# A change to a kernel

A Trainium2 kernel in raw Bass. Each change is traced through the code before it is run; then its result is given, and at the end why.

## The inputs

From the reference program:

~~~python
kernel_name = 'mk_decoder_preln_d1_seqx_r8_5ca915'
~~~

The reference program's inputs, by name, type and shape:

~~~text
x: float32 [8, 256, 128]
ctx_1024: float32 [8, 256, 128]
L0_attn_latent_queries: float32 [1, 64, 16, 8]
L0_attn_W_k: float32 [128, 128]
L0_attn_W_v: float32 [128, 128]
L0_attn_W_g: float32 [1024, 128]
L0_attn_W_p: float32 [128, 128]
L0_xattn_igate_kernel: float32 [384, 4]
L0_xattn_igate_bias: float32 [4]
L0_xattn_fgate_kernel: float32 [384, 4]
L0_xattn_fgate_bias: float32 [4]
L0_xattn_rms_scale: float32 [32]
L0_ffn_gate_w: float32 [8, 128]
L0_ffn_we_gate: float32 [8, 128, 128]
L0_ffn_we_up: float32 [8, 128, 128]
L0_ffn_we_down: float32 [8, 128, 128]
L0_ffn_ws_gate: float32 [256, 128]
L0_ffn_ws_up: float32 [256, 128]
L0_ffn_ws_down: float32 [128, 256]
~~~

## The kernel

This version passes the check below. Parts that the changes do not touch are left out, as marked.

~~~python
from contextlib import ExitStack
import numpy as np
import concourse.bass as bass
from concourse import mybir
ALU = mybir.AluOpType
ACT = mybir.ActivationFunctionType
AX_X = mybir.AxisListType.X
F32 = mybir.dt.float32
BF16 = mybir.dt.bfloat16
U32 = mybir.dt.uint32
B, T, C = 8, 256, 128
P = 128
TT = T // P
NT = B * TT
H, L, D = 16, 64, 8
HP = H // 2
NH, HD = 4, 32
BH = B * NH
E, I = 8, 128
NSH = 2
CAP = 640
BLK = 4
NB = NT // BLK
WV = 2 * D + 1
VCOLS = (HP - 1) * TT * WV + P
# ... lines 26 to 33 stand in the diff
    inv = (np.float32(1.0) / np.float32(10000.0) ** (np.arange(0, D, 2, dtype=np.float32) / np.float32(D))).astype(np.float32)
    ang = pos[None, :] * inv[(np.arange(C) % D) // 2][:, None]
    sign = np.where(np.arange(C) % 2 == 0, -1.0, 1.0).astype(np.float32)[:, None]
    latent = np.where(np.arange(L)[None, :] <= (np.arange(P) % L)[:, None], 0.0, NEG)
    i = np.arange(P)
    return {
        "ident": np.eye(P, dtype=np.float32),
        "rope_cos": np.cos(ang).astype(np.float32),
        "rope_sin": (np.sin(ang) * sign).astype(np.float32),
        "latent_mask": np.tile(latent, (1, 8)).astype(np.float32),
# ... lines 44 to 47 left out
class Chain:
    def __init__(self, eng, sem):
        self.eng, self.sem, self.total, self.base, self.k = eng, sem, 0, 0, 0
    def loop(self, t, per):
        self.total += self.k
        self.base, self.per, self.k = self.total + t * per, per, 0
# ... lines 54 to 57 left out
    def count(self, ins):
        self.k += 1
        ins.then_inc(self.sem, 1)
    def wait(self):
        self.eng.wait_ge(self.sem, self.base + self.k)
    def step(self, ins):
        self.count(ins)
        self.wait()
def decoder_layer(nc, a, out):
    scale = 1.0 / float(np.sqrt(D))
    qk_scale = 1.0 / float(np.sqrt(HD))
    with ExitStack() as ctx:
        def sb(name, shape, dt=F32):
            return ctx.enter_context(nc.sbuf_tensor(name, shape, dt))
        def pb(name, shape):
            return ctx.enter_context(nc.psum_tensor(name, shape, F32))
        def sem(name):
            return ctx.enter_context(nc.semaphore(name))
# ... lines 76 to 78 left out
        ctxT = sb("ctxT_s", [C, B * T])
        wk, wkr, wv, wp = (sb(n, [C, C]) for n in ("wk", "wkr", "wv", "wp"))
        wg = sb("wg", [C, H * L])
        qblk = sb("qblk_s", [C, HP, P])
        we_g, we_u, we_d = (sb(n, [P, E + NSH, P]) for n in ("we_g_s", "we_u_s", "we_d_s"))
        gate_w = sb("gate_w_s", [C, 96])
        kq, kk, kv = (sb(n, [C, B, 2 * BH]) for n in ("kq_s", "kk_s", "kv_s"))
        gate_bias = sb("gate_bias_s", [2 * BH, 1])
        rms = sb("rms_s", [P, TT, C])
        ident, ident_b = sb("ident_s", [P, P]), sb("ident_b", [P, P], BF16)
        cos, sin = sb("cos", [C, P]), sb("sin", [C, P])
        latent_mask, latent_mask_b = sb("latent_mask_s", [P, 512]), sb("latent_mask_b", [P, 512], BF16)
        causal, causal_b = sb("causal_s", [P, P]), sb("causal_b", [P, P], BF16)
        before, before_b = sb("before_s", [P, P]), sb("before_b", [P, P], BF16)
# ... lines 93 to 103 stand in the diff
        vaug = sb("vaug", [P, VCOLS])
        s_max, s_sub, prob, pT = sb("s_max", [P, 16]), sb("s_sub", [P, 1024]), sb("prob", [P, 1024]), sb("pT", [P, 1024])
        g_max, g_sub, g_exp = sb("g_max", [P, TT, H]), sb("g_sub", [P, TT, 1024]), sb("g_exp", [P, TT, 1024])
        eT = sb("eT", [P, HP, T])
        a_rden, a_n0, a_n1 = sb("a_rden", [P, HP, TT]), sb("a_n0", [P, HP, D]), sb("a_n1", [P, HP, D])
        lat = sb("lat", [P, HP, 32])
        wu, wnT = sb("wu", [P, 2, T]), sb("wnT", [C, T])
        w_rden, wn = sb("w_rden", [P, NH * HP]), sb("wn", [P, TT, C])
        krow, gr = sb("krow", [2 * BH, T]), sb("gr", [2 * BH, T])
# ... lines 113 to 127 left out
        top8, idx8, idxf = sb("top8", [P, NT, 8]), sb("idx8", [P, NT, 8], U32), sb("idxf", [P, 2, NT])
        wsum, wrec, w2 = sb("wsum", [P, NT]), sb("wrec", [P, NT]), sb("w2", [P, 2, NT])
        oh0, oh1, ohb = sb("oh0", [P, E, NT]), sb("oh1", [P, E, NT]), sb("ohb", [P, E, NT], BF16)
        carry, tot, pre, pos = (sb(n, [P, E, NT]) for n in ("carry", "tot", "pre", "pos"))
        ow0, ow1, ow, comb = (sb(n, [P, E, NT]) for n in ("ow0", "ow1", "ow", "comb"))
        act_warm = sb("act_warm", [P, 1])
        si = [sb(f"si{i}", [P, BLK * P]) for i in range(2)]
        hh = [sb(f"hh{i}", [P, BLK * P]) for i in range(2)]
        yw = [sb(f"yw{i}", [P, BLK, C]) for i in range(2)]
# ... lines 137 to 143 stand in the diff
        dve_own, act_own, pool_own = sem("dve_own"), sem("act_own"), sem("pool_own")
        krow_mm, krow_a = sem("krow_mm"), sem("krow_a")
        kv_mm, g_mm, s_mm, pt_mm, at_mm, et_mm = (sem(n) for n in ("kv_mm", "g_mm", "s_mm", "pt_mm", "at_mm", "et_mm"))
        wt_mm, wtr_mm, wn_mm, pr_mm, xn_mm, q_mm = (sem(n) for n in ("wt_mm", "wtr_mm", "wn_mm", "pr_mm", "xn_mm", "q_mm"))
# ... lines 148 to 157 stand in the diff
        lg_mm, lsub_v, lexp_a, ohb_v, cnt_mm, comb_v = (sem(n) for n in ("lg_mm", "lsub_v", "lexp_a", "ohb_v", "cnt_mm", "comb_v"))
        gu_mm, si_a, hh_v, dn_mm, yw_v, acc_p, fin_v = (sem(n) for n in ("gu_mm", "si_a", "hh_v", "dn_mm", "yw_v", "acc_p", "fin_v"))
        block = ctx.enter_context(nc.Block())
        x_dram = a["x"].rearrange("b (n p) d -> p (b n) d", p=P)
# ... lines 162 to 168 stand in the diff
        toks = lambda b: bass.ds(b * T, T)
# ... lines 170 to 180 stand in the diff
                sp.dma_start(dst[:], a[src]).then_inc(exp_ld, 16)
            def load_kv(b, par):
                for h in range(NH):
                    rows = slice(HD * h, HD * h + HD)
                    sp.dma_start(kTm[par][rows, h, :], a["ctxT"][rows, toks(b)]).then_inc(kv_ld[par], 16)
                sp.dma_start(vv[par][:], ctx_dram[b]).then_inc(kv_ld[par], 16)
            sp.wait_ge(const_p, 2)
            load_kv(0, 0)
            load_kv(1, 1)
            with sp.Fori(0, B // 2 - 1) as i:
                for par in range(2):
                    sp.wait_ge(pv_mm, 2 * i + par + 1)
                    load_kv(2 * i + par + 2, par)
            with sp.Fori(0, NB) as k:
                sp.wait_ge(fin_v, k + 1)
                sp.dma_start(out_dram[:, bass.ds(k * BLK, BLK), :], x[:, bass.ds(k * BLK, BLK), :]).then_inc(out_st, 16)
            sp.wait_ge(out_st, 16 * NB)
        @block.gpsimd
# ... lines 199 to 204 stand in the diff
            pool.memset(kTm[1][:], 0.0).then_inc(const_p, 1)
# ... lines 206 to 239 stand in the diff
            def sum_experts(k, first):
                for e in range(1, E):
                    pool.wait_ge(yw_v, k * E + e + 1)
                    if e > 1:
                        pool.wait_ge(acc_p, k * (E - 1) + e - 1)
                    elif not first:
                        pool.wait_ge(fin_v, k)
                    pool.tensor_tensor(acc[:], acc[:] if e > 1 else yw[0][:], yw[e % 2][:], ALU.add).then_inc(acc_p, 1)
            sum_experts(0, True)
            with pool.Fori(1, NB) as k:
                sum_experts(k, False)
# ... lines 251 to 259 stand in the diff
                    act.wait_ge(et_mm, 2 * b + n - 1)
                act.activation(g_exp[:, n, :], g_sub[:, n, :], ACT.Exp, scale=scale).then_inc(ge_a, 1)
            def copy_xnT(b):
# ... lines 263 to 288 stand in the diff
                if front:
                    act.wait_ge(pt_mm, t + 1)
# ... lines 291 to 307 stand in the diff
            own.step(act.activation(f_abs[f, :], gr[f, :], ACT.Abs))
            own.step(act.activation(f_exp[f, :], f_abs[f, :], ACT.Exp, scale=-1.0))
            act.activation(f_log[f, :], f_exp[f, :], ACT.Ln, bias=1.0).then_inc(flog_a, 1)
            act.wait_ge(m_v, 1)
            act.activation(em[:], m_row[:], ACT.Exp, scale=-1.0).then_inc(em_a, 1)
            act.wait_ge(rowT_v, 1)
            def mix_step(t, front=True, mid=True, tail=True):
                def decays(h):
                    act.wait_ge(d_mm, 4 * t + h + 1)
                    if mid or h >= 2:
                        act.wait_ge(c_v, 4 * t + h - 1)
                    d = halves(ps0, h)
                    g0 = rowT[:, 0, 0, bass.ds(t * NH + h, 1)]
                    g1 = rowT[:, 0, 1, bass.ds(t * NH + h, 1)]
                    act.activation(decay[:, h % 2, 0:T], d[:, 0:T], ACT.Exp, bias=g0).then_inc(d_a, 1)
                    act.activation(decay[:, h % 2, T:T + P], d[:, T:T + P], ACT.Exp, bias=g1).then_inc(d_a, 1)
                if front:
                    decays(0)
                    decays(1)
                if mid:
                    act.wait_ge(pv_mm, t)
                    if tail:
                        act.wait_ge(ht_mm, t - 1)
                    act.copy(hs[:], ps2[:, 0:T])
                    act.copy(ss[:], ps2[:, 512:512 + T]).then_inc(hs_a, 1)
                if front:
                    decays(2)
                if mid:
                    act.wait_ge(ht_mm, t)
# ... lines 337 to 342 stand in the diff
                    act.wait_ge(x3_mm, t - 1)
# ... lines 344 to 350 stand in the diff
            act.wait_ge(lsub_v, 1)
            act.activation(lexp[:], lsub[:], ACT.Exp).then_inc(lexp_a, 1)
            act.wait_ge(lexp_a, 1)
            act.activation(act_warm[:], lexp[:, 0, 0:1], ACT.Silu)
            def silus(k, first):
                for j in range(E + NSH):
                    n = k * (E + NSH) + j
                    act.wait_ge(gu_mm, n + 1)
                    if not first or j >= 2:
                        act.wait_ge(hh_v, n - 1)
                    act.activation(si[j % 2][:], halves(ps0, j), ACT.Silu).then_inc(si_a, 1)
# ... lines 362 to 365 left out
        def _(dve):
            own = Chain(dve, dve_own)
            tt = dve.tensor_tensor
            def stats(b, bn):
                for n in range(TT):
                    own.count(dve.bn_stats(bn[:, n, :], x[:, b * TT + n, :]))
            def moments(bn, mv, done):
                for n in range(TT):
                    ins = dve.bn_aggr(mv[:, n, :], bn[:, n, :])
# ... lines 375 to 388 stand in the diff
            own.step(dve.memset(lat[:], 0.0))
            for h2 in range(2):
                own.step(dve.memset(lat[64 * h2:64 * h2 + 64, :, 2 * D + h2:2 * D + h2 + 1], 1.0))
            own.step(dve.memset(vaug[:], 0.0))
            va = vaug[:, 0:HP * TT * WV].rearrange("q (p n j) -> q p n j", p=HP, n=TT)
            for n in range(TT):
                own.step(dve.memset(va[64 * n:64 * n + 64, :, n, 2 * D:WV], 1.0))
            own.step(dve.memset(zeros[:], 0.0))
            own.step(dve.memset(ones_f[:], 1.0))
# ... lines 398 to 416 stand in the diff
                    dve.wait_ge(used, used_count)
                v = ps[:].rearrange("p (g l) -> p g l", g=n_groups)
                own.step(dve.tensor_reduce(mx, v, AX_X, ALU.max))
                tt(dst.rearrange("p (g l) -> p g l", g=n_groups), v, mx.unsqueeze(2).to_broadcast([P, n_groups, L]),
                   ALU.subtract).then_inc(done, 1)
            def step(t, front=True, nxt=True, tail=True):
                first = not tail
                if nxt:
                    stats(t + 1, bn1)
                if front:
                    dve.wait_ge(kv_mm, t + 1)
                    if not first:
# ... lines 429 to 451 stand in the diff
                    own.step(dve.reciprocal(w_rden[:].rearrange("p (g h) -> p g h", h=2), w[:, :, 2 * D:2 * D + 2]))
                    tt(wn[:].rearrange("p n (g h d) -> p (n g) h d", h=2, d=D),
                       w[:, :, 0:2 * D].rearrange("p g (h d) -> p g h d", h=2),
                       w_rden[:].rearrange("p (g h) -> p g h", h=2).unsqueeze(3).to_broadcast([P, TT * HP, 2, D]),
                       ALU.mult).then_inc(wn_v, 1)
                if front:
                    subtract_max(ps2, H, g_max[:, 1, :], g_sub[:, 1, :], g_mm, 2 * t + 2,
                                 None if first else ge_a, 2 * t, gsub_v)
                if tail:
                    dve.wait_ge(pr_mm, t)
                    tt(x[:, tiles(t - 1), :], x[:, tiles(t - 1), :], ps4[:, 0:T].rearrange("p (n c) -> p n c", n=TT),
# ... lines 463 to 468 stand in the diff
                if front:
                    dve.wait_ge(at_mm, t + 1)
                    av = ps1[:].rearrange("q (p w) -> q p w", p=HP)
                    den = av[:, :, 0:TT * WV].rearrange("q p (n j) -> q p n j", n=TT)[:, :, :, 2 * D]
                    own.step(dve.reciprocal(a_rden[:], den))
                    for h2 in range(2):
                        r = slice(64 * h2, 64 * h2 + 64)
                        for n, dst in enumerate((a_n0, a_n1)):
# ... lines 477 to 482 stand in the diff
                                stats(t - 1, bn2)
                    if tail:
                        moments(bn2, mv2, var2_v)
# ... lines 486 to 499 stand in the diff
            dve.wait_ge(gates_mm, 1)
            dve.wait_ge(krow_a, 1)
            tt(gr[:], ps3[0:2 * BH, 0:T], krow[:], ALU.add).then_inc(gr_v, 1)
            dve.wait_ge(gr_v, 1)
            own.step(dve.tensor_scalar(f_min[f, :], gr[f, :], 0.0, None, ALU.min))
            dve.wait_ge(flog_a, 1)
            own.step(tt(logf[:], f_min[f, :], f_log[f, :], ALU.subtract))
            own.step(dve.tensor_tensor_scan(cs[:], logf[:], zeros[:], 0.0, ALU.add, ALU.add))
            tt(gi[:], gr[0:BH, :], cs[:], ALU.subtract).then_inc(gi_v, 1)
            dve.wait_ge(gi_v, 1)
            own.step(dve.tensor_tensor_scan(top[:], gi[:], gi[:], -3.0e38, ALU.max, ALU.max))
            tt(m_row[:], cs[:], top[:], ALU.add).then_inc(m_v, 1)
# ... lines 512 to 518 left out
            dve.tensor_copy(neg3[2 * BH:3 * BH, :], neg_r2[:]).then_inc(neg3_v, 1)
            dve.wait_ge(rowT_mm, 1)
            dve.tensor_copy(rowT[:].rearrange("p a n r -> p (a n r)"), ps4[:, 0:4 * BH]).then_inc(rowT_v, 1)
            dve.wait_ge(rowT_v, 1)
            def mix_step(t, par, front=True, mid=True, tail=True):
                def weigh(h):
# ... lines 525 to 528 left out
                    dve.scalar_tensor_tensor(out=cc[par][:, h, :], in0=halves(ps1, h)[:, 0:384], scalar=qk_scale,
                                             in1=decay[:, h % 2, :], op0=ALU.mult, op1=ALU.mult).then_inc(c_v, 1)
                if tail:
                    dve.wait_ge(y2_p, t - 1)
                    tt(x[:, tiles(t - 2), :], x[:, tiles(t - 2), :], y2[:], ALU.add).then_inc(x2_v, 1)
                    dve.wait_ge(x2_v, t - 1)
                if front:
                    weigh(0)
# ... lines 537 to 542 stand in the diff
                    moments(bn3, mv3, var3_v)
                if front:
                    weigh(2)
                if mid:
                    dve.wait_ge(ht_mm, t)
                    sums = ps3[:, 0:T].rearrange("p (n h d) -> p n h d", n=TT, h=NH)[:, :, :, 0]
                    tt(n4[:], sums, rowT[:, 1, :, bass.ds((t - 1) * NH, NH)], ALU.max).then_inc(n4_v, 1)
                    dve.wait_ge(n4_v, t)
                    own.step(dve.tensor_scalar(n4e[:], n4[:], RMS_EPS, None, ALU.add))
# ... lines 552 to 555 left out
                    dve.scalar_tensor_tensor(out=v4[:], in0=s4[:], scalar=1.0 / HD, in1=r4s[:],
                                             op0=ALU.mult, op1=ALU.mult).then_inc(var4_v, 1)
                if front:
                    weigh(3)
                if mid:
                    dve.wait_ge(rs4_p, t)
                    own.step(tt(f4[:], r4[:], rs4[:], ALU.mult))
                    if tail:
                        dve.wait_ge(y2_p, t - 1)
# ... lines 565 to 576 stand in the diff
            mix_step(2, 0)
            with dve.Fori(1, B // 2 - 0 - 1) as i:
                own.loop(i - 1, 2 * MIX_DVE_STEPS)
                mix_step(2 * i + 1, 1)
                mix_step(2 * i + 2, 0)
            own.end(B // 2 - 2)
            mix_step(B - 1, 1)
            mix_step(B, 0, front=False)
            mix_step(B + 1, 1, front=False, mid=False)
# ... lines 586 to 589 left out
            tt(lsub[:], lg, bc(lmax[:]), ALU.subtract).then_inc(lsub_v, 1)
# ... lines 591 to 597 left out
            dve.wait_ge(exp_ld, 16 * len(exp_loads))
# ... lines 599 to 609 left out
            tt(ohb[:], oh0[:], oh1[:], ALU.add).then_inc(ohb_v, 1)
# ... lines 611 to 616 left out
            dve.scalar_tensor_tensor(out=comb[:], in0=pos[:], scalar=float(CAP), in1=ow[:],
                                     op0=ALU.is_lt, op1=ALU.mult).then_inc(comb_v, 1)
            dve.wait_ge(comb_v, 1)
            def experts(k, first):
                def hidden(j):
# ... lines 622 to 625 left out
                    tt(hh[j % 2][:], halves(ps1, j), si[j % 2][:], ALU.mult).then_inc(hh_v, 1)
                def weighted(e):
# ... lines 628 to 630 left out
                    tt(yw[e % 2][:], halves(ps2, e).rearrange("p (n c) -> p n c", n=BLK),
                       comb[:, e, bass.ds(k * BLK, BLK)].unsqueeze(2).to_broadcast([P, BLK, C]), ALU.mult).then_inc(yw_v, 1)
# ... lines 633 to 638 left out
                own.step(tt(fin[:], xb, ps3[:].rearrange("p (n c) -> p n c", n=BLK), ALU.add))
                dve.wait_ge(acc_p, (k + 1) * (E - 1))
                tt(xb, fin[:], acc[:], ALU.add).then_inc(fin_v, 1)
            experts(0, True)
            with dve.Fori(1, NB) as k:
                own.loop(k - 1, 1)
                experts(k, False)
            own.end(NB - 1)
# ... lines 647 to 667 stand in the diff
                    if not first:
                        pe.wait_ge(eT_a, 2 * t - 1 + n)
                    for j in range(2):
                        ins = mm(ps[:, 512 * j:512 * j + 512], xnT[:, n * P:(n + 1) * P], wg[:, 512 * j:512 * j + 512],
                                 start=True, stop=True)
                    ins.then_inc(g_mm, 1)
                if front:
                    pe.wait_ge(xnT_a, t + 1)
                    mm(ps3[:, 0:P], wk[:], xkT[:], start=True, stop=True)
                    mm(ps3[:, P:2 * P], wkr[:], xkT[:], start=True, stop=True)
                    mm(ps3[:, 2 * P:3 * P], xkT[:], wv[:], start=True, stop=True).then_inc(kv_mm, 1)
                    gates(0, ps0)
                if tail:
                    pe.wait_ge(eT_a, 2 * t)
                    pe.wait_ge(lat_v, t)
                    if q:
                        pe.wait_ge(x1_v, t - 1)
                    for p in range(HP):
                        r = 32 * (p % 4)
                        ins = mm(ps4[r:r + 32, T * (p // 4):T * (p // 4) + T], lat[:, p, :], eT[:, p, :],
                                 start=True, stop=True)
# ... lines 689 to 694 stand in the diff
                        bank = ps1[:, 512 * half:512 * half + 512]
                        mm(bank, ident_b[:], latent_mask_b[:], start=True, stop=True)
                        for j in range(4):
                            ins = mm(bank[:, P * j:P * j + P], qblk[:, 4 * half + j, :], kT[:], start=False, stop=True,
# ... lines 699 to 738 stand in the diff
                        ins = pe.transpose(ps[:, p * P:(p + 1) * P], g_exp[:, n, p * P:(p + 1) * P], ident[:])
# ... lines 740 to 751 stand in the diff
            with pe.Fori(2, B - 1) as t:
# ... lines 753 to 758 stand in the diff
                ins = mm(ps3[0:2 * BH, 0:T], kq[:, b, :], qT[:, b * T:(b + 1) * T], start=(b == 0), stop=(b == B - 1))
            ins.then_inc(gates_mm, 1)
            pe.wait_ge(gi_v, 1)
            pe.wait_ge(em_a, 1)
            for i, src in enumerate((gi, em)):
                for n in range(TT):
                    o = (TT * i + n) * BH
                    ins = pe.transpose(ps4[:, o:o + BH], src[:, n * P:(n + 1) * P], ident[0:BH, 0:BH])
            ins.then_inc(rowT_mm, 1)
            pe.wait_ge(neg3_v, 1)
            pe.wait_ge(rowT_v, 1)
            def mix_step(t, par, front=True, mid=True, tail=True):
                def scores(h):
# ... lines 772 to 778 left out
                    mm(d[:, T:T + P], ident_b[:], causal_b[:], start=False, stop=True, skip_group_check=True).then_inc(d_mm, 1)
# ... lines 780 to 784 left out
                if front:
                    pe.wait_ge(kv_ld[par], KV_LOADS * 16 * ((t - par) // 2 + 1) if isinstance(t, int) else kv_count[0])
                    scores(0)
                    scores(1)
                if mid:
                    pe.wait_ge(c_v, 4 * t)
                    if tail:
                        pe.wait_ge(x3_a, t - 2) if x3_guard(t) else None
# ... lines 793 to 805 left out
                if mid:
# ... lines 807 to 810 left out
                    for src, ps in ((hs, ps4), (ss, ps3)):
                        for n in range(TT):
                            ins = pe.transpose(ps[:, n * P:(n + 1) * P], src[:, n * P:(n + 1) * P], ident[:])
                    ins.then_inc(ht_mm, 1)
# ... lines 815 to 821 stand in the diff
                        pe.wait_ge(x3_a, t - 2)
                    for n in range(TT):
                        ins = pe.transpose(ps2[:, n * P:(n + 1) * P], xn3[:, n, :], ident[:])
                    ins.then_inc(x3_mm, 1)
            x3_guard = lambda t: not isinstance(t, int) or t > 2
            kv_count = [0]
            mix_step(0, 0, mid=False, tail=False)
            mix_step(1, 1, tail=False)
# ... lines 830 to 838 left out
            pe.wait_ge(exp_ld, 16 * len(exp_loads))
# ... lines 840 to 848 left out
            mm(ps3[:, P:2 * P], ones_b[:], ohf, start=True, stop=True).then_inc(cnt_mm, 1)
            def experts(k, first):
                def up(j):
# ... lines 852 to 857 left out
                    mm(halves(ps1, j), we_u[:, e, :], cols, start=True, stop=True).then_inc(gu_mm, 1)
                def down(j):
# ... lines 860 to 862 left out
                    if j == 0:
                        pe.wait_ge(comb_v, 1) if first else pe.wait_ge(fin_v, k)
                    if not shared and (not first or j - NSH >= 2):
                        pe.wait_ge(yw_v, k * E + j - NSH - 1)
                    ps = ps3[:] if shared else halves(ps2, j)
# ... lines 868 to 880 left out
def kernel(x, ctx_1024, L0_attn_latent_queries, L0_attn_W_k, L0_attn_W_v, L0_attn_W_g, L0_attn_W_p,
# ... lines 882 to 888 left out
    qblk = np.zeros((H, D, HP, 2, L), np.float32)
# ... lines 890 to 906 left out
    arrays = {
# ... lines 908 to 912 left out
        "gate_bias": con(np.concatenate([np.tile(L0_xattn_igate_bias, B), np.tile(L0_xattn_fgate_bias, B)])[:, None]),
        "rms": con(np.broadcast_to(np.tile(L0_xattn_rms_scale, NH), (P, TT, C))),
# ... lines 915 to 921 left out
    ins = {n: nc.dram_tensor(f"in_{n}", v.shape, mybir.dt.from_np(v.dtype), kind="ExternalInput").ap() for n, v in arrays.items()}
# ... lines 923 to 926 left out
~~~

## The check

Each version is built for the chip and then run in the instruction-level simulator with its race detector on. The run must end, and the outputs must be finite and agree with the reference within bounds. A version can fail by a data race, a semaphore race, a deadlock, NaN or inf, wrong values, a read of memory that it has not written, or a refusal by the build. The simulator fills memory that was never written with NaN and refuses most reads of bytes that still belong to an earlier tile.

## Change 1, to the kernel above

~~~diff
--- before.py
+++ after.py
@@ -26,8 +26,8 @@
 LN_EPS = 1e-5
 RMS_EPS = 1e-6
 KV_LOADS = NH + 1
-ATTN_DVE_STEPS = 21
-MIX_DVE_STEPS = 9
+ATTN_DVE_STEPS = 18
+MIX_DVE_STEPS = 8
 NEG = -1.0e30
 def constants():
     pos = np.concatenate([np.arange(L) + n * P for n in range(TT)]).astype(np.float32)
@@ -93,11 +93,13 @@
         ones_b, ones_f = sb("ones_b", [P, P], BF16), sb("ones_f", [P, HD])
         pick = sb("pick", [3 * BH, BH, P], BF16)
         ids = sb("ids", [P, E, NT])
+        minus = sb("minus", [P, TT])
         mhalf, ln_eps, rms_eps = sb("mhalf", [P, TT * NH]), sb("ln_eps", [P, TT]), sb("rms_eps", [P, TT, NH])
         bn1, bn2, bn3 = (sb(f"bn{i}", [P, TT, 6]) for i in (1, 2, 3))
         mv1, mv2, mv3 = (sb(f"mv{i}", [P, TT, 2]) for i in (1, 2, 3))
         ve1, ve2, ve3 = (sb(f"ve{i}", [P, TT]) for i in (1, 2, 3))
         rs1, rs2, rs3 = (sb(f"rs{i}", [P, TT]) for i in (1, 2, 3))
+        nb1, nb2, nb3 = (sb(f"nb{i}", [P, TT]) for i in (1, 2, 3))
         xn1, xn2, xn3 = (sb(f"xn{i}", [P, TT, C]) for i in (1, 2, 3))
         xnT, xkT = sb("xnT", [C, T]), sb("xkT", [C, P])
         k1, k2, kT = sb("k1", [C, P]), sb("k2", [C, P]), sb("kT", [C, P])
@@ -137,7 +139,7 @@
         acc, fin = sb("acc", [P, BLK, C]), sb("fin", [P, BLK, C])
         ps0, ps1, ps2 = pb("ps0", [P, 1024]), pb("ps1", [P, 1024]), pb("ps2", [P, 1024])
         ps3, ps4 = pb("ps3", [P, 512]), pb("ps4", [P, 512])
-        x_ld, attn_ld, rows_ld, mix_ld, exp_ld = (sem(n) for n in ("x_ld", "attn_ld", "rows_ld", "mix_ld", "exp_ld"))
+        x0_ld, x_ld, attn_ld, mask_ld, rows_ld, exp_ld = (sem(n) for n in ("x0_ld", "x_ld", "attn_ld", "mask_ld", "rows_ld", "exp_ld"))
         kv_ld = [sem(f"kv_ld{i}") for i in range(2)]
         out_st = sem("out_st")
         const_v, const_p = sem("const_v"), sem("const_p")
@@ -148,10 +150,10 @@
         ge_a, p_a, wu_a, wnT_a, xnT_a, pT_a, eT_a, qT_a = (sem(n) for n in ("ge_a", "p_a", "wu_a", "wnT_a", "xnT_a", "pT_a", "eT_a", "qT_a"))
         var1_v, var2_v, var3_v = sem("var1_v"), sem("var2_v"), sem("var3_v")
         rs1_p, rs2_p, rs3_p = sem("rs1_p"), sem("rs2_p"), sem("rs3_p")
-        xn1_v, xn2_v, xn3_v = sem("xn1_v"), sem("xn2_v"), sem("xn3_v")
-        kT_v, v_v, gsub_v, ssub_v, lat_v, wn_v, x1_v = (sem(n) for n in ("kT_v", "v_v", "gsub_v", "ssub_v", "lat_v", "wn_v", "x1_v"))
-        kkv_v, gates_mm, gr_v, flog_a, m_v, em_a, gi_v, neg3_v, rowT_mm, rowT_v = (
-            sem(n) for n in ("kkv_v", "gates_mm", "gr_v", "flog_a", "m_v", "em_a", "gi_v", "neg3_v", "rowT_mm", "rowT_v"))
+        xn1_a, xn2_a, xn3_a = sem("xn1_a"), sem("xn2_a"), sem("xn3_a")
+        kT_v, v_a, gsub_v, ssub_v, lat_v, wn_v, x1_v = (sem(n) for n in ("kT_v", "v_a", "gsub_v", "ssub_v", "lat_v", "wn_v", "x1_v"))
+        kkv_a, gates_mm, gr_v, flog_a, m_v, em_a, gi_v, neg3_v, rowT_mm, rowT_v = (
+            sem(n) for n in ("kkv_a", "gates_mm", "gr_v", "flog_a", "m_v", "em_a", "gi_v", "neg3_v", "rowT_mm", "rowT_v"))
         d_mm, qk_mm, d_a, c_v, pv_mm, hs_a, ht_mm = (sem(n) for n in ("d_mm", "qk_mm", "d_a", "c_v", "pv_mm", "hs_a", "ht_mm"))
         sq_a, n4_v, var4_v, rs4_p, y_v, y2_p, x2_v, x3_mm, x3_a = (
             sem(n) for n in ("sq_a", "n4_v", "var4_v", "rs4_p", "y_v", "y2_p", "x2_v", "x3_mm", "x3_a"))
@@ -162,7 +164,8 @@
         ctx_dram = a["ctx"].rearrange("b (n p) d -> b p n d", p=P)
         out_dram = out.rearrange("b (n p) d -> p (b n) d", p=P)
         attn_loads = ((wk, "wkT"), (wkr, "wkrT"), (wv, "wvT"), (cos, "rope_cos"), (sin, "rope_sin"), (wg, "wgT"),
-                      (qblk, "qblk"), (latent_mask, "latent_mask"), (wp, "wpT"), (causal, "causal_mask"), (before, "before"))
+                      (qblk, "qblk"), (wp, "wpT"))
+        mask_loads = ((latent_mask, "latent_mask"), (causal, "causal_mask"), (before, "before"))
         rows_loads = ((ctxT, "ctxT"), (kq, "kq"), (kk, "kk"), (kv, "kv"), (gate_bias, "gate_bias"), (rms, "rms"))
         exp_loads = ((gate_w, "gate_w"), (ids, "expert_ids"), (we_g, "we_g"), (we_u, "we_u"), (we_d, "we_d"))
         tiles = lambda b: bass.ds(b * TT, TT)
@@ -170,11 +173,11 @@
         halves = lambda ps, j: ps[:, 512 * (j % 2):512 * (j % 2) + 512]
         @block.sync
         def _(sp):
-            sp.dma_start(ident[:], a["ident"]).then_inc(x_ld, 16)
-            for half in (slice(0, 2), slice(2, NT)):
-                sp.dma_start(x[:, half, :], x_dram[:, half, :]).then_inc(x_ld, 16)
+            sp.dma_start(x[:, 0:TT, :], x_dram[:, 0:TT, :]).then_inc(x0_ld, 16)
+            sp.dma_start(ident[:], a["ident"]).then_inc(x0_ld, 16)
             for dst, src in attn_loads:
                 sp.dma_start(dst[:], a[src]).then_inc(attn_ld, 16)
+            sp.dma_start(x[:, TT:NT, :], x_dram[:, TT:NT, :]).then_inc(x_ld, 16)
             for dst, src in rows_loads:
                 sp.dma_start(dst[:], a[src]).then_inc(rows_ld, 16)
             for dst, src in exp_loads:
@@ -199,6 +202,7 @@
         def _(pool):
             own = Chain(pool, pool_own)
             own.step(pool.memset(mhalf[:], -0.5))
+            own.step(pool.memset(minus[:], -1.0))
             own.step(pool.memset(ln_eps[:], LN_EPS))
             own.step(pool.memset(rms_eps[:], RMS_EPS))
             pool.memset(kTm[0][:], 0.0).then_inc(const_p, 1)
@@ -206,34 +210,40 @@
             def root(var_ready, b, var, eps, ve, rs, done):
                 pool.wait_ge(var_ready, b + 1)
                 own.step(pool.tensor_tensor(ve, var, eps, ALU.add))
-                pool.tensor_tensor(rs, ve, mhalf[:, 0:TT] if var.shape[-1] == TT else mh4, ALU.pow).then_inc(done, 1)
+                pool.tensor_tensor(rs, ve, mh4, ALU.pow).then_inc(done, 1)
+            def scale_bias(var_ready, b, mv, ve, rs, nb, done):
+                pool.wait_ge(var_ready, b + 1)
+                own.count(pool.tensor_tensor(nb, mv[:, :, 0], minus[:], ALU.mult))
+                own.step(pool.tensor_tensor(ve, mv[:, :, 1], ln_eps[:], ALU.add))
+                own.step(pool.tensor_tensor(rs, ve, mhalf[:, 0:TT], ALU.pow))
+                pool.tensor_tensor(nb, nb, rs, ALU.mult).then_inc(done, 1)
             mh4 = mhalf[:].rearrange("p (n h) -> p n h", n=TT)
             def attn_step(t, first=False, last=False, front=True, tail=True):
                 if front:
-                    root(var1_v, t + 1, mv1[:, :, 1], ln_eps[:], ve1[:], rs1[:], rs1_p)
-                if tail:
-                    root(var2_v, t - 1, mv2[:, :, 1], ln_eps[:], ve2[:], rs2[:], rs2_p)
-            root(var1_v, 0, mv1[:, :, 1], ln_eps[:], ve1[:], rs1[:], rs1_p)
+                    scale_bias(var1_v, t + 1, mv1, ve1[:], rs1[:], nb1[:], rs1_p)
+                if tail:
+                    scale_bias(var2_v, t - 1, mv2, ve2[:], rs2[:], nb2[:], rs2_p)
+            scale_bias(var1_v, 0, mv1, ve1[:], rs1[:], nb1[:], rs1_p)
             attn_step(0, tail=False)
             with pool.Fori(1, B - 1) as t:
-                own.loop(t - 1, 2)
+                own.loop(t - 1, 6)
                 attn_step(t)
             own.end(B - 2)
             attn_step(B - 1, front=False)
             attn_step(B, front=False)
             def mix_step(t, mid=True, tail=True):
                 if tail:
-                    root(var3_v, t - 2, mv3[:, :, 1], ln_eps[:], ve3[:], rs3[:], rs3_p)
+                    scale_bias(var3_v, t - 2, mv3, ve3[:], rs3[:], nb3[:], rs3_p)
                 if mid:
                     root(var4_v, t - 1, v4[:], rms_eps[:], ve4[:], rs4[:], rs4_p)
                     pool.wait_ge(y_v, t)
                     if tail:
                         pool.wait_ge(x2_v, t - 1)
                     pool.tensor_tensor(y2[:], y1[:], rms[:], ALU.mult).then_inc(y2_p, 1)
-            pool.wait_ge(kkv_v, 2)
+            pool.wait_ge(kkv_a, 2)
             mix_step(1, tail=False)
             with pool.Fori(2, B + 1) as t:
-                own.loop(t - 2, 2)
+                own.loop(t - 2, 4)
                 mix_step(t)
             own.end(B - 1)
             mix_step(B + 1, mid=False)
@@ -251,9 +261,12 @@
         @block.scalar
         def _(act):
             own = Chain(act, act_own)
-            act.wait_ge(krow_mm, 1)
-            act.wait_ge(rows_ld, 16 * len(rows_loads))
-            act.activation(krow[:], ps4[0:2 * BH, 0:T], ACT.Identity, bias=gate_bias[:]).then_inc(krow_a, 1)
+            for dst, src in mask_loads:
+                act.dma_start(dst[:], a[src]).then_inc(mask_ld, 16)
+            def context_rows():
+                act.wait_ge(krow_mm, 1)
+                act.wait_ge(rows_ld, 16 * len(rows_loads))
+                act.activation(krow[:], ps1[0:2 * BH, 0:T], ACT.Identity, bias=gate_bias[:]).then_inc(krow_a, 1)
             def exp_gates(b, n, first):
                 act.wait_ge(gsub_v, 2 * b + n + 1)
                 if not first:
@@ -263,26 +276,48 @@
                 act.wait_ge(xn_mm, b + 1)
                 act.copy(xkT[:].rearrange("c (n t) -> c n t", n=TT), ps3[:, 0:T].rearrange("c (n t) -> c n t", n=TT)[:, :, 0:L])
                 act.copy(xnT[:], ps3[:, 0:T]).then_inc(xnT_a, 1)
+            def normalise(t, rs, nb, xn, ready, used, done, first):
+                act.wait_ge(ready, t + 1)
+                if not first:
+                    act.wait_ge(used, t)
+                for n in range(TT):
+                    ins = act.activation(xn[:, n, :], x[:, t * TT + n, :], ACT.Identity, bias=nb[:, n:n + 1], scale=rs[:, n:n + 1])
+                ins.then_inc(done, 1)
+            normalise(0, rs1, nb1, xn1, rs1_p, xn_mm, xn1_a, True)
             copy_xnT(0)
             def step(t, front=True, nxt=True, tail=True, q=True):
                 if front:
-                    exp_gates(t, 0, not tail)
+                    act.wait_ge(kT_v, t + 1)
+                    if tail:
+                        act.wait_ge(at_mm, t)
+                    vps = ps3[:, 2 * P:3 * P].rearrange("q (p j) -> q p j", p=HP)
+                    va = vaug[:, 0:HP * TT * WV].rearrange("q (p n j) -> q p n j", p=HP, n=TT)
+                    act.copy(va[0:64, :, 0, 0:2 * D], vps[0:64])
+                    act.copy(va[64:128, :, 1, 0:2 * D], vps[64:128]).then_inc(v_a, 1)
+                if q:
+                    normalise(t - 2, rs2, nb2, xn2, rs2_p, q_mm, xn2_a, isinstance(t, int) and t == 2)
+                if nxt:
+                    normalise(t + 1, rs1, nb1, xn1, rs1_p, xn_mm, xn1_a, False)
                 if tail:
                     act.wait_ge(wt_mm, t)
                     act.copy(wu[:].rearrange("p g t -> p (g t)"), ps4[:]).then_inc(wu_a, 1)
                 if front:
-                    act.wait_ge(ssub_v, t + 1)
-                    if tail:
-                        act.wait_ge(pt_mm, t)
-                    act.activation(prob[:], s_sub[:], ACT.Exp, scale=scale).then_inc(p_a, 1)
+                    exp_gates(t, 0, not tail)
                 if q:
                     act.wait_ge(q_mm, t - 1)
                     act.copy(qT[:, toks(t - 2)], ps3[:, T:2 * T]).then_inc(qT_a, 1)
                 if front:
-                    exp_gates(t, 1, not tail)
-                if tail:
-                    act.wait_ge(wn_mm, t)
-                    act.copy(wnT[:], ps4[:, 0:T]).then_inc(wnT_a, 1)
+                    act.wait_ge(ssub_v, t + 1)
+                    if tail:
+                        act.wait_ge(pt_mm, t)
+                    act.activation(prob[:], s_sub[:], ACT.Exp, scale=scale).then_inc(p_a, 1)
+                def copy_eT(n, ps):
+                    act.wait_ge(et_mm, 2 * t + n + 1)
+                    act.copy(eT[:, :, n * P:(n + 1) * P], ps[:].rearrange("p (h t) -> p h t", h=HP)).then_inc(eT_a, 1)
+                if front:
+                    if tail:
+                        act.wait_ge(wt_mm, t)
+                    copy_eT(0, ps0)
                 if nxt:
                     act.wait_ge(g_mm, 2 * t + 2)
                     copy_xnT(t + 1)
@@ -291,17 +326,19 @@
                     if tail:
                         act.wait_ge(at_mm, t)
                     act.copy(pT[:], ps1[:]).then_inc(pT_a, 1)
-                    if tail:
-                        act.wait_ge(wt_mm, t)
-                    for n, ps in enumerate((ps0, ps2)):
-                        act.wait_ge(et_mm, 2 * t + n + 1)
-                        act.copy(eT[:, :, n * P:(n + 1) * P], ps[:].rearrange("p (h t) -> p h t", h=HP)).then_inc(eT_a, 1)
+                if tail:
+                    act.wait_ge(wn_mm, t)
+                    act.copy(wnT[:], ps4[:, 0:T]).then_inc(wnT_a, 1)
+                if front:
+                    exp_gates(t, 1, not tail)
+                    copy_eT(1, ps2)
             step(0, tail=False, q=False)
             step(1, q=False)
             with act.Fori(2, B - 1) as t:
                 step(t)
             step(B - 1, nxt=False)
             step(B, front=False, nxt=False)
+            context_rows()
             step(B + 1, front=False, nxt=False, tail=False)
             act.wait_ge(gr_v, 1)
             f = slice(BH, 2 * BH)
@@ -337,6 +374,8 @@
                     if tail:
                         act.wait_ge(var4_v, t - 1)
                     act.activation(sq[:].rearrange("p g d -> p (g d)"), ps4[:, 0:T], ACT.Square).then_inc(sq_a, 1)
+                if tail:
+                    normalise(t - 2, rs3, nb3, xn3, rs3_p, x3_mm, xn3_a, isinstance(t, int) and t == 2)
                 if front:
                     decays(3)
                 if tail:
@@ -344,7 +383,8 @@
                     act.copy(xT[:, toks(t - 2)], ps2[:, 0:T]).then_inc(x3_a, 1)
             mix_step(0, mid=False, tail=False)
             mix_step(1, tail=False)
-            with act.Fori(2, B) as t:
+            mix_step(2)
+            with act.Fori(3, B) as t:
                 mix_step(t)
             mix_step(B, front=False)
             mix_step(B + 1, front=False, mid=False)
@@ -375,14 +415,7 @@
                     if n < TT - 1:
                         own.count(ins)
                 ins.then_inc(done, 1)
-            def normalise(b, mv, rs, xn, done):
-                for n in range(TT):
-                    ins = dve.tensor_scalar(xn[:, n, :], x[:, b * TT + n, :], mv[:, n, 0:1], rs[:, n:n + 1],
-                                            ALU.subtract, ALU.mult)
-                    if n < TT - 1:
-                        own.step(ins)
-                ins.then_inc(done, 1)
-            dve.wait_ge(x_ld, 48)
+            dve.wait_ge(x0_ld, 32)
             stats(0, bn1)
             own.wait()
             moments(bn1, mv1, var1_v)
@@ -398,19 +431,16 @@
             own.step(dve.memset(ones_b[:], 1.0))
             own.step(dve.memset(carry[:], 1.0))
             own.step(dve.memset(carry[:, :, 0:1], 0.0))
-            dve.wait_ge(attn_ld, 16 * len(attn_loads))
             own.step(dve.tensor_copy(ident_b[:], ident[:]))
+            dve.wait_ge(mask_ld, 16 * len(mask_loads))
             own.step(dve.tensor_copy(latent_mask_b[:], latent_mask[:]))
             own.step(dve.tensor_copy(causal_b[:], causal[:]))
             own.step(dve.tensor_copy(before_b[:], before[:]))
             for part in range(3):
                 dve.tensor_copy(pick[BH * part:BH * part + BH],
                                 ident[0:BH, 0:BH].unsqueeze(2).to_broadcast([BH, BH, P])).then_inc(const_v, 1)
-            dve.wait_ge(rs1_p, 1)
-            normalise(0, mv1, rs1, xn1, xn1_v)
-            dve.wait_ge(rows_ld, 16 * len(rows_loads))
-            tt(kk[:], kk[:], kv[:], ALU.add).then_inc(kkv_v, 1)
-            dve.tensor_scalar(rms[:], rms[:], 1.0, None, ALU.add).then_inc(kkv_v, 1)
+            dve.wait_ge(x_ld, 16)
+            dve.wait_ge(attn_ld, 16 * len(attn_loads))
             def subtract_max(ps, n_groups, mx, dst, ready, count, used, used_count, done):
                 dve.wait_ge(ready, count)
                 if used is not None:
@@ -429,23 +459,15 @@
                         dve.wait_ge(s_mm, t)
                     own.step(tt(k1[:], ps3[:, 0:P], cos[:], ALU.mult))
                     own.step(tt(k2[:], ps3[:, P:2 * P], sin[:], ALU.mult))
+                    if nxt:
+                        dve.wait_ge(rs1_p, t + 1)
                     tt(kT[:], k1[:], k2[:], ALU.add).then_inc(kT_v, 1)
                 if nxt:
                     moments(bn1, mv1, var1_v)
                 if front:
-                    if not first:
-                        dve.wait_ge(at_mm, t)
-                    vps = ps3[:, 2 * P:3 * P].rearrange("q (p j) -> q p j", p=HP)
-                    own.step(dve.tensor_copy(va[0:64, :, 0, 0:2 * D], vps[0:64]))
-                    dve.tensor_copy(va[64:128, :, 1, 0:2 * D], vps[64:128]).then_inc(v_v, 1)
-                if front:
                     subtract_max(ps0, H, g_max[:, 0, :], g_sub[:, 0, :], g_mm, 2 * t + 1,
                                  None if first else ge_a, 2 * t - 1, gsub_v)
                     subtract_max(ps1, 16, s_max[:], s_sub[:], s_mm, t + 1, None if first else p_a, t, ssub_v)
-                if nxt:
-                    dve.wait_ge(rs1_p, t + 2)
-                    dve.wait_ge(xn_mm, t + 1)
-                    normalise(t + 1, mv1, rs1, xn1, xn1_v)
                 if tail:
                     dve.wait_ge(wtr_mm, t)
                     w = ps4[:].rearrange("p (g j) -> p g j", j=32)
@@ -463,6 +485,7 @@
                        ALU.add).then_inc(x1_v, 1)
                     dve.wait_ge(x1_v, t)
                     if not front:
+                        dve.wait_ge(rs2_p, t - 1)
                         stats(t - 1, bn2)
                         own.wait()
                         moments(bn2, mv2, var2_v)
@@ -477,6 +500,8 @@
                             o = WV * n + D * h2
                             if h2 == 1 and n == 0:
                                 own.wait()
+                                if tail:
+                                    dve.wait_ge(rs2_p, t - 1)
                             own.count(tt(dst[r], av[r, :, o:o + D],
                                          a_rden[r, :, n:n + 1].to_broadcast([64, HP, D]), ALU.mult))
                             if tail and h2 == n == 0:
@@ -486,14 +511,14 @@
                         dve.wait_ge(wt_mm, t)
                     own.step(tt(lat[0:64, :, 0:D], a_n0[0:64], a_n1[0:64], ALU.add))
                     tt(lat[64:128, :, D:2 * D], a_n0[64:128], a_n1[64:128], ALU.add).then_inc(lat_v, 1)
-                if tail:
-                    dve.wait_ge(rs2_p, t)
-                    normalise(t - 1, mv2, rs2, xn2, xn2_v)
             step(0, tail=False)
             with dve.Fori(1, B - 1) as t:
                 own.loop(t - 1, ATTN_DVE_STEPS)
                 step(t)
             own.end(B - 2)
+            dve.wait_ge(rows_ld, 16 * len(rows_loads))
+            tt(kk[:], kk[:], kv[:], ALU.add).then_inc(kkv_a, 1)
+            dve.tensor_scalar(rms[:], rms[:], 1.0, None, ALU.add).then_inc(kkv_a, 1)
             step(B - 1, nxt=False)
             step(B, front=False, nxt=False)
             f = slice(BH, 2 * BH)
@@ -537,6 +562,8 @@
                 if tail:
                     stats(t - 2, bn3)
                     own.wait()
+                    if x3_guard(t):
+                        dve.wait_ge(rs3_p, t - 2)
                 if front:
                     weigh(1)
                 if tail:
@@ -565,12 +592,6 @@
                     tt(y1[:].rearrange("p n (h d) -> p (n h) d", h=NH), ps4[:, 0:T].rearrange("p (g d) -> p g d", d=HD),
                        f4[:].rearrange("p n h -> p (n h)").unsqueeze(2).to_broadcast([P, TT * NH, HD]),
                        ALU.mult).then_inc(y_v, 1)
-                if tail:
-                    dve.wait_ge(rs3_p, t - 1)
-                    dve.wait_ge(var3_v, t - 1)
-                    if x3_guard(t):
-                        dve.wait_ge(x3_mm, t - 2)
-                    normalise(t - 2, mv3, rs3, xn3, xn3_v)
             x3_guard = lambda t: not isinstance(t, int) or t > 2
             mix_step(0, 0, mid=False, tail=False)
             mix_step(1, 1, tail=False)
@@ -647,21 +668,21 @@
         @block.tensor
         def _(pe):
             mm = pe.matmul
-            pe.wait_ge(rows_ld, 16 * len(rows_loads))
-            pe.wait_ge(kkv_v, 1)
-            for b in range(B):
-                ins = mm(ps4[0:2 * BH, 0:T], kk[:, b, :], ctxT[:, b * T:(b + 1) * T], start=(b == 0), stop=(b == B - 1))
-            ins.then_inc(krow_mm, 1)
+            def context_rows():
+                pe.wait_ge(rows_ld, 16 * len(rows_loads))
+                pe.wait_ge(kkv_a, 1)
+                pe.wait_ge(lat_v, B)
+                for b in range(B):
+                    ins = mm(ps1[0:2 * BH, 0:T], kk[:, b, :], ctxT[:, b * T:(b + 1) * T], start=(b == 0), stop=(b == B - 1))
+                ins.then_inc(krow_mm, 1)
             def transpose_xn(b):
-                pe.wait_ge(xn1_v, b + 1)
+                pe.wait_ge(xn1_a, b + 1)
                 for n in range(TT):
                     ins = pe.transpose(ps3[:, n * P:(n + 1) * P], xn1[:, n, :], ident[:])
                 ins.then_inc(xn_mm, 1)
-            pe.wait_ge(x_ld, 48)
+            pe.wait_ge(x0_ld, 32)
             transpose_xn(0)
             pe.wait_ge(attn_ld, 16 * len(attn_loads))
-            pe.wait_ge(const_v, 3)
-            pe.wait_ge(krow_a, 1)
             def step(t, front=True, nxt=True, tail=True, q=True):
                 first = not tail
                 def gates(n, ps):
@@ -689,6 +710,8 @@
                     ins.then_inc(wt_mm, 1)
                 if front:
                     pe.wait_ge(kT_v, t + 1)
+                    if first:
+                        pe.wait_ge(const_v, 3)
                     if not first:
                         pe.wait_ge(lat_v, t)
                     for half in range(2):
@@ -699,40 +722,26 @@
                                      skip_group_check=True)
                     ins.then_inc(s_mm, 1)
                 if q:
-                    pe.wait_ge(xn2_v, t - 1)
+                    pe.wait_ge(xn2_a, t - 1)
                     if front:
-                        pe.wait_ge(v_v, t + 1)
+                        pe.wait_ge(v_a, t + 1)
                     for n in range(TT):
                         ins = pe.transpose(ps3[:, T + n * P:T + n * P + P], xn2[:, n, :], ident[:])
                     ins.then_inc(q_mm, 1)
+                if front:
+                    gates(1, ps2)
                 if tail:
                     pe.wait_ge(wu_a, t)
                     for n in range(TT):
                         for g in range(2):
                             ins = pe.transpose(ps4[:, (2 * n + g) * P:(2 * n + g + 1) * P], wu[:, g, n * P:(n + 1) * P], ident[:])
                     ins.then_inc(wtr_mm, 1)
-                if front:
-                    gates(1, ps2)
-                if tail:
-                    pe.wait_ge(wn_v, t)
-                    for n in range(TT):
-                        ins = pe.transpose(ps4[:, n * P:(n + 1) * P], wn[:, n, :], ident[:])
-                    ins.then_inc(wn_mm, 1)
                 if nxt:
-                    pe.wait_ge(v_v, t + 1)
                     if q:
                         pe.wait_ge(qT_a, t - 1)
+                    else:
+                        pe.wait_ge(v_a, t + 1)
                     transpose_xn(t + 1)
-                if front:
-                    pe.wait_ge(p_a, t + 1)
-                    for p in range(HP):
-                        ins = pe.transpose(ps1[:, p * P:(p + 1) * P], prob[:, p * P:(p + 1) * P], ident[:])
-                    ins.then_inc(pt_mm, 1)
-                if tail:
-                    pe.wait_ge(wnT_a, t)
-                    for n in range(TT):
-                        ins = mm(ps4[:, n * P:(n + 1) * P], wnT[:, n * P:(n + 1) * P], wp[:], start=True, stop=True)
-                    ins.then_inc(pr_mm, 1)
                 def transpose_gates(n, ps):
                     pe.wait_ge(ge_a, 2 * t + n + 1)
                     for p in range(HP):
@@ -740,12 +749,27 @@
                     ins.then_inc(et_mm, 1)
                 if front:
                     transpose_gates(0, ps0)
+                    pe.wait_ge(p_a, t + 1)
+                    for p in range(HP):
+                        ins = pe.transpose(ps1[:, p * P:(p + 1) * P], prob[:, p * P:(p + 1) * P], ident[:])
+                    ins.then_inc(pt_mm, 1)
+                if tail:
+                    pe.wait_ge(wn_v, t)
+                    for n in range(TT):
+                        ins = pe.transpose(ps4[:, n * P:(n + 1) * P], wn[:, n, :], ident[:])
+                    ins.then_inc(wn_mm, 1)
+                if front:
                     pe.wait_ge(pT_a, t + 1)
-                    pe.wait_ge(v_v, t + 1)
                     for p in range(HP):
                         w = p * TT * WV
                         ins = mm(ps1[:, p * P:(p + 1) * P], pT[:, p * P:(p + 1) * P], vaug[:, w:w + P], start=True, stop=True)
                     ins.then_inc(at_mm, 1)
+                if tail:
+                    pe.wait_ge(wnT_a, t)
+                    for n in range(TT):
+                        ins = mm(ps4[:, n * P:(n + 1) * P], wnT[:, n * P:(n + 1) * P], wp[:], start=True, stop=True)
+                    ins.then_inc(pr_mm, 1)
+                if front:
                     transpose_gates(1, ps2)
             step(0, tail=False, q=False)
             step(1, q=False)
@@ -753,6 +777,7 @@
                 step(t)
             step(B - 1, nxt=False)
             step(B, front=False, nxt=False)
+            context_rows()
             step(B + 1, front=False, nxt=False, tail=False)
             pe.wait_ge(qT_a, B)
             for b in range(B):
@@ -815,7 +840,7 @@
                 if front:
                     scores(3)
                 if tail:
-                    pe.wait_ge(xn3_v, t - 1)
+                    pe.wait_ge(xn3_a, t - 1)
                     if mid:
                         pe.wait_ge(hs_a, t)
                     else:
~~~

### Trace

1. Hunks in order.
- Step constants: 21→18 and 9→8.
- New SBUF: `minus`, `nb1..nb3`.
- Semaphores: `x0_ld` and `mask_ld` are added, `mix_ld` goes, `xn*_v`, `v_v` and `kkv_v` are renamed `_a`.
- Loads: the two loads of `x` get separate semaphores, `x0_ld` and `x_ld`; the masks move to the ScalarE queue.
- GpSimd: `scale_bias` writes `nb`, `ve`, `rs`; loop counts become 6 and 4.
- ScalarE: late `context_rows` on `ps1`, `normalise`, the v copies into `vaug`, a new step order, and mix step 2 peeled.
- VectorE: normalise and v copies go, `rs*_p` guards come in, the `kk`/`rms` adds move after the loop.
- TensorE: `context_rows` is late, gates(1) comes earlier, the transposes are reordered, `const_v` is waited in step 0.

2. Counts. A VectorE attention step loses one counted instruction per normalise (two) and one v copy: 21-3=18. Mix loses one: 8. `scale_bias` counts nb, ve, rs = 3, so attention has 6 and mix 3+1=4. Attention trips are t=1..6 with `own.end(6)`; mix trips are t=2..8 with `own.end(7)`. All agree.

3. Names and loads. `mix_ld` had no DMA incrementing it in the printed sync block, so nothing could usefully wait on it. `x0_ld` takes two DMAs and is waited at 32; `mask_ld` takes three and is waited at 48; `x_ld` is waited at 16 before VectorE's `stats(1)`. The Trainium skill (DMA page) says only the full increment proves landing, and every wait is for the full total. ident, cos and sin are covered. `minus` is written by an `own.step` before use. ACTIVATE with [P,1] scale and bias pointers is legal.

4. `ps3` at t=2. kv matmuls follow `xnT_a` 3, and the step-1 copies precede that on ScalarE. VectorE reads, giving `kT_v` 3; ScalarE v copies give `v_a` 3; TensorE q transposes wait `v_a` 3; the qT copy gives `qT_a` 1; `transpose_xn(3)` waits `qT_a` 1. At t=0 and t=1 the `else` waits `v_a`. At t=8 the q transposes wait `xn2_a` 7, issued after the step-7 qT copy on the strict FIFO engine. Ordered.

5. Deadlock in attention? ScalarE at t: v copies, normalise(t-2) (`rs2_p` t-1, made after VectorE step t-1), normalise(t+1) (`rs1_p` t+2, from moments just after `kT_v`), wu, exp 0, qT, prob, eT 0, xnT, pT, wnT, exp 1, eT 1. TensorE: kv, gates 0, wt, s, q, gates 1, wtr, xn, et 0, pt, wn, at, pr, et 1. Each wait points to something earlier in the other list: `et_mm` 2t+1 needs, among others, `ge_a` 2t+1, `wu_a` t, `qT_a` and `xn1_a`. No cycle.

6. Are `bn1`, `bn2`, `mv1`, `mv2` overwritten early? `rs1_p` t+1 precedes moments(bn1). `stats(t+1, bn1)` follows `at_mm` t, which TensorE issues after waiting `xn1_a` t+1, hence after `var1_v` t+1. `stats(t-1, bn2)` follows `at_mm` t+1, after `xn2_a` t-1, hence `var2_v` t-1. `rs2_p` t-1 precedes moments(bn2). Closed.

7. New readers of `rs1`/`nb1` and `rs2`/`nb2` are on ScalarE while GpSimd rewrites them. `var1_v` t+2 comes after `kv_mm` t+1, which needs `xnT_a` t+1, after normalise(t). `var2_v` t comes after `at_mm` t+1, after `xn2_a` t-1. With front off, t=8: `var2_v` 8 follows `pr_mm` 8, and TensorE waited `xn2_a` 7 before that. Closed by TensorE's wait.

8. `context_rows`. `ps1` is written after `lat_v` 8, after VectorE's last read of `ps1`. `krow_a` then precedes `gr`, and mix scores follow `rowT_v`. `kk` is added after `rows_ld` and read after `kkv_a` 1; `rms` is read after 2. `vaug` is rewritten after `at_mm` t and read after `pT_a`. Fine.

9. Mix, `bn3` and `mv3`. `stats(t-2)` follows `y2_p` t-1, and GpSimd waited `var3_v` t-2 before that multiply. `rs3_p` t-2 protects `mv3`. `xn3` is guarded by `x3_mm` t-2. ScalarE's normalise before `decays(3)` needs `rs3_p` t-1, after VectorE's weigh(1), and `x3_mm` t-2, from the step before, so no cycle.

10. Mix, `rs3` and `nb3`: what stops GpSimd's rewrite for tile t-2 while ScalarE still reads tile t-3 from ScalarE step t-1? GpSimd's only gate is `var3_v` t-1. Middle trip t=4: VectorE weighs head 3 of step 3 and head 0 of step 4 first. Their waits stand in left-out lines, but they consume `decay`, which ScalarE writes after normalise(1). Ordered. At t=8: weigh(3) of step 7 is still present and consumes `decays(3)` of step 7, issued after normalise(5). Ordered.

11. t=9 (`mix_step(B + 1, front=False, mid=False)`). The reader is ScalarE step 8, `normalise(6, rs3, nb3, ...)`, placed after `sq_a` 8; step 8 has `front=False`, so no `decays(3)` follows. Its finish is published by `xn3_a` 7 alone, then by `x3_mm` 7 and `x3_a` 7.
The writer is GpSimd step 9: `pool.wait_ge(var3_v, 8)`, then nb = mean times minus, then rs. Backwards from `var3_v` 8: VectorE step 9 waits `y2_p` 8, `x2_v` 8, own and `rs3_p` 7. `rs3_p` 7 is GpSimd's own increment. `y2_p` 8 needs `y_v` 8 and `x2_v` 7. `y_v` 8 needs `rs4_p` 8, `var4_v` 8, `y2_p` 7, `ht_mm` 8 and the squares.
`ht_mm` 8 is issued by TensorE before its `pe.wait_ge(xn3_a, 7)`. `sq_a` 8 is before normalise(6) in ScalarE's queue. The left-out lines 552 to 555 sit in the reduction of `sq`; a wait for `sq_a` 8 there does not cover a later instruction.

12. Could an old wait cover it? The old VectorE normalise read `rs3` itself and waited `x3_mm` t-2; both are gone. `x3_a` 7 and `xn3_a` 7 are waited only by TensorE, and no TensorE result after them reaches VectorE or GpSimd before `var3_v` 8. The write of `nb3`/`rs3` for tile 7 and the read for tile 6 stay unordered, though in time the read likely comes first, so values would probably be right.

13. Weighing: counts, `ps3`, the reordering and the attention guards hold. The one opening is the final mix drain, where GpSimd rewrites `nb3` and `rs3` with no wait behind ScalarE's normalise(6). The forecast is a data race; the uncertainty is in the left-out lines.

Verdict before the run: it fails with a data race (chance of passing: 30 in 100).

### Result

The version failed with a data race.

~~~text
RaceCondition: Single-core race (core 0)
WRITE(nb3) without proper synchronization with prior op READ(nb3) which is Activation instruction #251, but this WRITE is only synchronized with Activation instructions through #250.
Prior Instruction I-788 : ACT Activation wait:S[x3_mm]>=6 out=[dt.float32@xn3_set:[[256, 128], [1, 128]]] in=[dt.float32@x_res_set+1536:[[2048, 128], [1, 128]], dt.float32@nb3_set:[[2, 128], [1, 1]], dt.float32@rs3_set:[[2, 128], [1, 1]], 0] func=ActivationFunctionType.Identity 
Current Instruction I-292 :  PL TensorTensor wait:S[var3_v]>=8 out=[dt.float32@nb3_set:[[2, 128], [1, 2]]] in=[dt.float32@mv3_set:[[4, 128], [2, 2]], dt.float32@minus_set:[[2, 128], [1, 2]]] op=AluOpType.mult  update:S[pool_own]++1
~~~

## Trying a fix

Step 11 found this fault: I-292 is GpSimd's `nb3` write behind `var3_v` 8, and I-788, Activation #251, reads `x` at 1536 = 12 * 128, the first tile of `normalise(6)`. GpSimd needs `xn3_a` 7 before that write; only this last call lacks the cover of a later `decays(3)`.

~~~diff
--- before.py
+++ after.py
@@ -234,4 +234,6 @@
             def mix_step(t, mid=True, tail=True):
                 if tail:
+                    if not mid:
+                        pool.wait_ge(xn3_a, t - 2)
                     scale_bias(var3_v, t - 2, mv3, ve3[:], rs3[:], nb3[:], rs3_p)
                 if mid:
~~~

At t=9 the wait is for `xn3_a` 7, which both reads of `normalise(6)` precede, so `nb3` and `rs3` are covered. That normalise needs only `rs3_p` 7 from GpSimd's step 8, so there is no cycle. The eighth increment needs `rs3_p` 8, made after the wait, so the semaphore is not raced. `pool_own` counts stay unchanged. The remaining risk is a later fault behind left-out lines. Chance of passing: 90 in 100.

The patched version passed the check.

The run confirms that `xn3_a` 7 was the missing wait, in the simulator; the patched version was not run on a chip. The patch cures the fault and gives up only GpSimd's freedom to start its last `scale_bias` before `normalise(6)` ends. "only this last call lacks the cover" rests on `weigh`'s left-out waits. The earlier mix calls still lean on that indirect path, and naming `xn3_a` there would make them independent of it.

## Why change 1 failed

A write needs a semaphore path from the earlier read on another engine; the rule comes from the check's message and the code. Before the change VectorE itself read `rs3`, and its later `moments(bn3, mv3, var3_v)` in the same queue released GpSimd's next write.

On a chip the hazard is real: the Trainium skill's architecture page says engines are ordered only by semaphores. The chain to `var3_v` 8 is long, but no wait makes the read come first; actual corruption was not shown.

The trace in hindsight. The forecast was right, and step 11 decided it. Step 10 leaned on waits in the left-out lines of `weigh`, and step 11 allowed for a `sq_a` wait in the left-out reduction. The message settles the latter doubt: synchronisation ends one ScalarE instruction before the normalise. Step 12's remark on `rs3` and `nb3` names the same missing order, and the patched version's wait closes it. Its view that values would probably be right was not tested.

To carry over. When a consumer moves to another engine, find a semaphore path from its last read to the producer's next write in every step, and check each peeled drain step by itself, since switched-off work may have carried the only order.
